# A change to a kernel

A Trainium2 kernel in Tile for eight cores. Each change is traced through the code before it is run; then its result is given, and at the end why.

## The inputs

From the reference program:

~~~python
kernel_name = 'mk_vit_tower_d1_tok_img512_r4_c966cf'
~~~

The reference program's inputs, by name, type and shape, before any split over the cores:

~~~text
x: bfloat16 [64, 3, 224, 224]
L0_tok_W: bfloat16 [128, 2352]
L0_tok_b: bfloat16 [128]
L0_tok_class_token: bfloat16 [1, 128]
L0_tok_pos_embed: bfloat16 [65, 128]
L0_attn_Wq: bfloat16 [128, 128]
L0_attn_bq: bfloat16 [128]
L0_attn_Wk: bfloat16 [128, 128]
L0_attn_bk: bfloat16 [128]
L0_attn_Wv: bfloat16 [128, 128]
L0_attn_bv: bfloat16 [128]
L0_attn_Wo: bfloat16 [128, 128]
L0_attn_bo: bfloat16 [128]
L0_ffn_ln_scale: bfloat16 [128]
L0_ffn_ln_bias: bfloat16 [128]
L0_ffn_shared_in_w: bfloat16 [512, 128]
L0_ffn_shared_out_w: bfloat16 [128, 256]
L0_ffn_shared_out_b: bfloat16 [128]
L0_ffn_expert_in_w: bfloat16 [512, 128]
L0_ffn_expert_out_weight: bfloat16 [8, 128, 256]
L0_ffn_expert_out_bias: bfloat16 [8, 128]
L0_ffn_group_gate_w: bfloat16 [2, 128]
L0_ffn_expert_gate_w: bfloat16 [8, 128]
L0_ffn_group_bias: bfloat16 [2]
L0_ffn_expert_bias: bfloat16 [8]
~~~

## The kernel

This version passes the check below.

~~~python
from concourse import mybir
import concourse.bass as bass
BF = mybir.dt.bfloat16
F32 = mybir.dt.float32
ALU = mybir.AluOpType
ACT = mybir.ActivationFunctionType
AX = mybir.AxisListType
LN_EPS = 1e-5
NI = 4
NW = 2
SEQ = 65
L = NI * SEQ
NP = NI * 64
H = NI // 2
def input_shard_spec():
    return {"x": (("core_a", "core_b", "hbm"), None, None, None)}
def kernel(tc, ins, outs):
    nc = tc.nc
    x = ins["x"]
    out = outs[0]
    V, S, G, T = nc.vector, nc.scalar, nc.gpsimd, nc.tensor
    with tc.sbuf_pool(name="const", bufs=1) as cp, \
            tc.sbuf_pool(name="work", bufs=2) as wp, \
            tc.psum_pool(name="pbig", bufs=2) as pbig, \
            tc.psum_pool(name="psml", bufs=4) as psml:
        def big(name):
            return pbig.tile([128, 2, 512], F32, name=name, tag="big")
        def sml(shape, dt, name):
            return psml.tile(shape, dt, name=name, tag="m")
        W = cp.tile([128, 128 * 56], BF, name="W")
        nc.sync.dma_start(out=W[:, :2352], in_=ins["L0_tok_W"][:, :])
        xt = [[cp.tile([128, H, 3584], BF, name=f"xt{w}{hf}") for hf in range(2)] for w in range(NW)]
        for w in range(NW):
            for hf in range(2):
                (V, G)[hf].memset(xt[w][hf][64 * hf + 32:64 * hf + 64].bitcast(F32), 0.0)
        def load_x(w, engs):
            k = 0
            for i in range(NI):
                hf, j = divmod(i, H)
                for c in range(3):
                    eng = engs[k % len(engs)]
                    k += 1
                    eng.dma_start(
                        out=xt[w][hf][64 * hf + 14 * c:64 * hf + 14 * (c + 1), j, :].rearrange("p (a b) -> p a b", a=8),
                        in_=x[w * NI + i, c].rearrange("(a p e) w -> p a (e w)", a=8, e=2))
        load_x(0, [nc.sync])
        load_x(1, [nc.sync])
        ident = cp.tile([128, 128], BF, name="ident")
        G.memset(ident[:], 0.0)
        G.affine_select(out=ident[:], in_=ident[:], compare_op=ALU.not_equal, fill=1.0, base=0,
                        pattern=[[-1, 128]], channel_multiplier=1)
        ones = cp.tile([128, 128], BF, name="ones")
        V.memset(ones[:], 1.0)
        wz = cp.tile([128, 512], BF, name="wz")
        V.memset(wz[:], 0.0)
        V.memset(W[:, 2352:3584].bitcast(F32), 0.0)
        V.memset(W[:, 3584 + 2352:].bitcast(F32), 0.0)
        vec = cp.tile([32, 128], BF, name="vec")
        V.memset(vec[:], 0.0)
        wu = big("wu")
        for k in range(10):
            T.matmul(wu[:, k % 2, :], lhsT=ones[:], rhs=wz[:], start=True, stop=True)
        pe = cp.tile([65, 128], BF, name="pe")
        G.dma_start(out=pe[:], in_=ins["L0_tok_pos_embed"][:, :])
        rows = ["L0_tok_b", None, "L0_attn_bq", "L0_attn_bk", "L0_attn_bv", "L0_attn_bo", "L0_ffn_ln_scale", "L0_ffn_ln_bias"]
        for r, n in enumerate(rows):
            src = ins["L0_tok_class_token"][:, :] if n is None else ins[n][:].unsqueeze(0)
            G.dma_start(out=vec[r:r + 1, :], in_=src)
        wqkvo = cp.tile([128, 4, 128], BF, name="wqkvo")
        for r, n in enumerate(["L0_attn_Wq", "L0_attn_Wk", "L0_attn_Wv", "L0_attn_Wo"]):
            G.dma_start(out=wqkvo[:, r, :], in_=ins[n][:, :])
        G.dma_start(out=vec[8:10, :], in_=ins["L0_ffn_group_gate_w"][:, :])
        G.dma_start(out=vec[10:18, :], in_=ins["L0_ffn_expert_gate_w"][:, :])
        grow = cp.tile([1, 10], BF, name="grow")
        G.dma_start(out=grow[:, 0:2], in_=ins["L0_ffn_group_bias"][:].unsqueeze(0))
        G.dma_start(out=grow[:, 2:10], in_=ins["L0_ffn_expert_bias"][:].unsqueeze(0))
        win = cp.tile([128, 2, 4, 128], BF, name="win")
        nc.sync.dma_start(out=win[:, 1], in_=ins["L0_ffn_expert_in_w"].rearrange("(a p) c -> p a c", p=128))
        nc.sync.dma_start(out=win[:, 0], in_=ins["L0_ffn_shared_in_w"].rearrange("(a p) c -> p a c", p=128))
        wex = cp.tile([128, 8, 256], BF, name="wex")
        nc.sync.dma_start(out=wex[:], in_=ins["L0_ffn_expert_out_weight"].rearrange("e c k -> c e k"))
        wso = cp.tile([128, 256], BF, name="wso")
        nc.sync.dma_start(out=wso[:], in_=ins["L0_ffn_shared_out_w"][:, :])
        eb = cp.tile([9, 128], BF, name="eb")
        G.dma_start(out=eb[0:8, :], in_=ins["L0_ffn_expert_out_bias"][:, :])
        G.dma_start(out=eb[8:9, :], in_=ins["L0_ffn_shared_out_b"][:].unsqueeze(0))
        S.preload_act_table_set("natural_log_exp_and_others")
        onem = cp.tile([128, 128], BF, name="onem")
        V.memset(onem[:], 1.0 / 128)
        onem32 = cp.tile([128, 128], F32, name="onem32")
        V.memset(onem32[:], 1.0 / 128)
        cmat = cp.tile([128, 128], BF, name="cmat")
        V.tensor_sub(cmat[:], ident[:], onem[:])
        cmat32 = cp.tile([128, 128], F32, name="cmat32")
        V.tensor_copy(cmat32[:], cmat[:])
        b16 = cp.tile([128, 8, 16], BF, name="b16")
        G.affine_select(out=b16[:], in_=ones[:].rearrange("p (a b) -> p a b", a=8), compare_op=ALU.is_ge, fill=0.0,
                        base=0, pattern=[[-16, 8], [0, 16]], channel_multiplier=1)
        G.affine_select(out=b16[:], in_=b16[:], compare_op=ALU.is_ge, fill=0.0,
                        base=15, pattern=[[16, 8], [0, 16]], channel_multiplier=-1)
        parm = cp.tile([128, 2], F32, name="parm")
        for p in range(2):
            V.reduce_sum(parm[:, p:p + 1], b16[:, p::2, 0], axis=AX.X)
        id64 = cp.tile([128, 64], BF, name="id64")
        V.tensor_add(id64[:], ident[:, 0:64], ident[:, 64:128])
        halfo = cp.tile([128, 2, 65], BF, name="halfo")
        V.memset(halfo[:], 0.0)
        V.memset(halfo[0:64, 0, :], 1.0)
        V.memset(halfo[64:128, 1, :], 1.0)
        oexp = cp.tile([65, 2, 2, 16], BF, name="oexp")
        V.memset(oexp[:], 0.0)
        for p in range(2):
            V.memset(oexp[:, p, p, :], 1.0)
        thr = cp.tile([128, 4, 4], F32, name="thr")
        V.memset(thr[:], -1e-37)
        G.affine_select(out=thr[:], in_=thr[:], compare_op=ALU.is_gt,
                        fill=0.0, base=0, pattern=[[1, 4], [-1, 4]], channel_multiplier=0)
        epsc = cp.tile([128, 3], F32, name="epsc")
        V.memset(epsc[:, 0:1], LN_EPS)
        V.memset(epsc[:, 1:2], LN_EPS * LN_EPS / (1.0 + LN_EPS))
        V.memset(epsc[:, 2:3], 1e-6)
        ones32 = cp.tile([1, 128], F32, name="ones32")
        V.memset(ones32[:], 1.0)
        vex = [cp.tile([65, 2, NI, 4, 2, 16], BF, name=f"vex{w}") for w in range(NW)]
        for w in range(NW):
            G.memset(vex[w][:], 0.0)
        hT = [cp.tile([128, NI, SEQ], F32, name=f"hT{w}") for w in range(NW)]
        hb = [cp.tile([128, NI, SEQ], BF, name=f"hb{w}") for w in range(NW)]
        h2 = [cp.tile([128, NP + (NI * NW if w == NW - 1 else 0)], F32, name=f"h2{w}") for w in range(NW)]
        qcm = cp.tile([128, 8], BF, name="qcm")
        cnt = []
        for w in range(NW):
            c_ = cp.tile([128, 3, 9], BF, name=f"cnt{w}")
            V.memset(c_[:, :, 8:9], 1.0)
            cnt.append(c_)
        mine = cp.tile([128, 5, 128], BF, name="mine")
        V.memset(mine[:, 4, :], 0.0)
        every = cp.tile([128, 8, 5, 128], BF, name="every")
        V.tensor_copy(W[:, 3584:3584 + 2352], W[:, 0:2352])
        WT = cp.tile([128, 56, 128], BF, name="WT")
        Wv = W[:].rearrange("p (m s) -> p m s", s=56)
        for g in range(7):
            pt = sml([128, 8, 128], BF, "pt")
            for u in range(8):
                T.transpose(pt[:, u, :], Wv[:, :, g * 8 + u], ident[:])
            if g % 2:
                S.copy(WT[:, g * 8:(g + 1) * 8, :], pt[:])
            else:
                V.tensor_copy(WT[:, g * 8:(g + 1) * 8, :], pt[:])
        def tokens_mm(w):
            tps = [sml([128, H, 64], F32, f"tok{hf}") for hf in range(2)]
            xv = [xt[w][hf][64 * hf:64 * hf + 64].rearrange("p i (a e x j) -> p i a e x j", a=8, e=2, x=8) for hf in range(2)]
            for s in range(56):
                for hf in range(2):
                    T.matmul(tps[hf][:].rearrange("p i (a x) -> p i a x", a=8), lhsT=WT[64 * hf:64 * hf + 64, s, :],
                             rhs=xv[hf][:, :, :, s // 28, :, s % 28], start=s == 0, stop=s == 55)
            return tps
        def tokens_out(w, tps):
            for dst in (hb[w], hT[w]):
                for hf in range(2):
                    V.scalar_tensor_tensor(out=dst[:, hf * H:(hf + 1) * H, 1:65], in0=tps[hf][:], scalar=colf[:, 0:1],
                                           in1=peT[:, 1:65].unsqueeze(1).broadcast_to([128, H, 64]), op0=ALU.add, op1=ALU.mult)
        tps0 = tokens_mm(0)
        pv = sml([128, 96], BF, "pv")
        T.transpose(pv[:, 0:32], vec[:, :], ident[0:32, 0:32])
        colf = cp.tile([128, 32], F32, name="colf")
        V.tensor_copy(colf[:], pv[:, 0:32])
        gT = cp.tile([128, 10], BF, name="gT")
        V.tensor_copy(gT[:], pv[:, 8:18])
        pv2 = sml([128, 66], BF, "pv2")
        T.transpose(pv2[:, 0:65], pe[:, :], ident[0:65, 0:65])
        peT = cp.tile([128, 65], BF, name="peT")
        V.tensor_copy(peT[:], pv2[:, 0:65])
        ccol = cp.tile([128, 1], F32, name="ccol")
        V.tensor_mul(ccol[:], colf[:, 1:2], peT[:, 0:1])
        for w in range(NW):
            V.tensor_copy(hT[w][:, :, 0], ccol[:].broadcast_to([128, NI]))
            V.tensor_copy(hb[w][:, :, 0], ccol[:].broadcast_to([128, NI]))
        wT = cp.tile([128, 4, 128], BF, name="wT")
        pt = sml([128, 4, 128], BF, "ptq")
        for r in range(4):
            T.transpose(pt[:, r, :], wqkvo[:, r, :], ident[:])
        S.copy(wT[:], pt[:, 0:4, :])
        bvb = cp.tile([128, 2], BF, name="bvb")
        V.tensor_copy(bvb[:, 0:1], colf[:, 4:5])
        V.tensor_copy(bvb[:, 1:2], colf[:, 7:8])
        bo2 = cp.tile([128, 1], F32, name="bo2")
        pb = sml([128, 16], F32, "pb")
        T.matmul(pb[:, 0:1], lhsT=wT[:, 3, :], rhs=bvb[:, 0:1], start=True, stop=True)
        V.tensor_add(bo2[:], pb[:, 0:1], colf[:, 5:6])
        ls2 = cp.tile([128, 1], F32, name="ls2")
        V.tensor_scalar_mul(ls2[:], colf[:, 6:7], (1.0 + LN_EPS) ** -0.5)
        gT32 = cp.tile([128, 10], F32, name="gT32")
        V.tensor_scalar_mul(gT32[:], colf[:, 8:18], ls2[:])
        pg = sml([1, 10], F32, "pg")
        T.matmul(pg[:], lhsT=bvb[:, 1:2], rhs=gT[:], start=True, stop=True)
        grow32 = cp.tile([1, 10], F32, name="grow32")
        V.tensor_add(grow32[:], pg[:], grow[:])
        tokens_out(0, tps0)
        def attention(w):
            last = w == NW - 1
            hbf = hb[w][:].rearrange("p i s -> p (i s)")
            hc = sml([128, L], F32, "hc")
            T.matmul(hc[:], lhsT=cmat[:], rhs=hbf, start=True, stop=True)
            sq = wp.tile([128, L], BF, name="sq")
            S.square(sq[:], hc[:])
            va = sml([128, L], F32, "va")
            T.matmul(va[:], lhsT=onem[:], rhs=sq[:], start=True, stop=True)
            rstd = wp.tile([128, L], F32, name="rstd")
            S.activation(rstd[:], va[:], ACT.Ln, bias=epsc[:, 0:1])
            S.activation(rstd[:], rstd[:], ACT.Exp, scale=-0.5)
            xn = wp.tile([128, NI, SEQ], BF, name="xn")
            xnf = xn[:].rearrange("p i s -> p (i s)")
            V.tensor_mul(xnf, hc[:], rstd[:])
            kp = sml([128, L], F32, "kp")
            T.matmul(kp[:], lhsT=wT[:, 1, :], rhs=xnf, start=True, stop=True)
            kr = wp.tile([128, NI, SEQ], BF, name="kr")
            krf = kr[:].rearrange("p i s -> p (i s)")
            V.tensor_scalar(krf, kp[:], colf[:, 3:4], 0.0, op0=ALU.add, op1=ALU.max)
            qp = sml([128, L], F32, "qp")
            T.matmul(qp[:], lhsT=wT[:, 0, :], rhs=xnf, start=True, stop=True)
            qr = wp.tile([128, L], BF, name="qr")
            S.activation(qr[:], qp[:], ACT.Relu, bias=colf[:, 2:3])
            ks = sml([128, L], F32, "ks")
            T.matmul(ks[:], lhsT=b16[:].rearrange("p a b -> p (a b)"), rhs=krf, start=True, stop=True)
            rk = wp.tile([128, L], F32, name="rk")
            S.activation(rk[:], ks[:], ACT.Ln, bias=epsc[:, 2:3])
            S.activation(rk[:], rk[:], ACT.Exp, scale=-1.0)
            kx = wp.tile([128, 2, NI, SEQ], BF, name="kx")
            for p in range(2):
                V.tensor_scalar_mul(kx[:, p].rearrange("p i s -> p (i s)"), krf, parm[:, p:p + 1])
            q = wp.tile([128, NI, SEQ], BF, name="q")
            qf = q[:].rearrange("p i s -> p (i s)")
            V.tensor_mul(qf, qr[:], rk[:])
            qx = wp.tile([128, NI, 2, 64], BF, name="qx")
            for p in range(2):
                V.tensor_scalar_mul(qx[:, :, p, :], q[:, :, 1:65], parm[:, p:p + 1])
            vp = sml([65, NI, 4, 2, 16], F32, "vp")
            for i in range(NI):
                T.matmul(vp[:, i].rearrange("p r a d -> p (r a d)"), lhsT=xn[:, i, :], rhs=wT[:, 2, :], start=True, stop=True)
            for p in range(2):
                S.copy(vex[w][:, p, :, :, p, :], vp[:, :, :, p, :])
            if w == 0:
                V.tensor_mul(qcm[:], b16[:, :, 0], q[:, 0, 0:1].broadcast_to([128, 8]))
            npair = NI // 2
            ngm = wp.tile([128, 4, npair, 2], BF, name="ngm")
            dg = [wp.tile([128, 2, npair, 2, 64], BF, name=f"dg{r2}") for r2 in range(2)]
            for r2 in range(2):
                s1 = big("s1")
                for i in range(NI):
                    pr, hf = divmod(i, 2)
                    for rr in range(2):
                        r = 2 * r2 + rr
                        T.matmul(s1[64 * hf:64 * hf + 64, rr, pr * 130:(pr + 1) * 130].rearrange("q (a s) -> q a s", a=2),
                                 lhsT=q[32 * r:32 * r + 32, i, 1:65], rhs=kx[32 * r:32 * r + 32, :, i, :], start=True, stop=True)
                V.tensor_reduce(ngm[:, 2 * r2:2 * r2 + 2].rearrange("q r b a -> q r (b a)"),
                                s1[:, :, 0:npair * 130].rearrange("q r (c s) -> q r c s", s=65),
                                axis=AX.X, op=ALU.max, negate=True)
                for pr in range(npair):
                    V.tensor_mul(dg[r2][:, :, pr],
                                 id64[:].unsqueeze(1).unsqueeze(1).broadcast_to([128, 2, 2, 64]),
                                 ngm[:, 2 * r2:2 * r2 + 2, pr, :].unsqueeze(3).broadcast_to([128, 2, 2, 64]))
            c1 = sml([8, NI, SEQ], F32, "c1")
            T.matmul(c1[:].rearrange("h i s -> h (i s)"), lhsT=qcm[:], rhs=krf, start=True, stop=True)
            ngc = wp.tile([8, NI], F32, name="ngc")
            V.tensor_reduce(ngc[:], c1[:], axis=AX.X, op=ALU.max, negate=True)
            dgc = wp.tile([8, NI, 8], BF, name="dgc")
            V.tensor_mul(dgc[:], ident[0:8, 0:8].unsqueeze(1).broadcast_to([8, NI, 8]), ngc[:].unsqueeze(2).broadcast_to([8, NI, 8]))
            P = wp.tile([65, 4, 2, NI, SEQ], BF, name="P")
            for r2 in range(2):
                st = big("st")
                stv = [st[0:65, rr, :].rearrange("s (i a q) -> s i a q", a=2, i=NI) for rr in range(2)]
                for i in range(NI):
                    for rr in range(2):
                        r = 2 * r2 + rr
                        T.matmul(stv[rr][:, i], lhsT=kr[32 * r:32 * r + 32, i, :], rhs=qx[32 * r:32 * r + 32, i],
                                 start=i == 0, stop=False, skip_group_check=True)
                for rr in range(2):
                    for i in range(NI):
                        pr, hf = divmod(i, 2)
                        T.matmul(stv[rr][:, i], lhsT=halfo[:, hf, :], rhs=dg[r2][:, rr, pr], start=False, stop=i == NI - 1,
                                 skip_group_check=True)
                    S.activation(P[:, 2 * r2 + rr, :, :, 1:65], stv[rr].rearrange("s i a q -> s a i q"), ACT.Exp)
            sc = sml([65, NI, 8], F32, "sc")
            for i in range(NI):
                T.matmul(sc[:, i, :], lhsT=kr[:, i, :], rhs=qcm[:], start=True, stop=False, skip_group_check=True)
                T.matmul(sc[:, i, :], lhsT=ones[0:8, 0:65], rhs=dgc[:, i, :], start=False, stop=True, skip_group_check=True)
            S.activation(P[:, :, :, :, 0].rearrange("s r a i -> s (r a) i"), sc[:].rearrange("s i h -> s h i"), ACT.Exp)
            den = sml([128, NI, SEQ], F32, "den")
            av = sml([128, NI, SEQ], F32, "av")
            for p in range(2):
                for r in range(4):
                    T.matmul(den[32 * r:32 * r + 32], lhsT=oexp[:, p].rearrange("s a d -> s (a d)"), rhs=P[:, r, p],
                             start=p == 0, stop=p == 1, tile_position=(0, 32 * r), skip_group_check=True)
            for i in range(NI):
                for p in range(2):
                    for r in range(4):
                        T.matmul(av[32 * r:32 * r + 32, i, :], lhsT=vex[w][:, p, i, r].rearrange("s a d -> s (a d)"), rhs=P[:, r, p, i, :],
                                 start=p == 0, stop=p == 1, tile_position=(0, 32 * r), skip_group_check=True)
            rd = wp.tile([128, L], F32, name="rd")
            S.activation(rd[:], den[:].rearrange("p i s -> p (i s)"), ACT.Ln)
            S.activation(rd[:], rd[:], ACT.Exp, scale=-1.0)
            at = wp.tile([128, NI, SEQ], BF, name="at")
            atf = at[:].rearrange("p i s -> p (i s)")
            V.tensor_mul(atf, av[:].rearrange("p i s -> p (i s)"), rd[:])
            op = sml([128, NI, SEQ], F32, "op")
            T.matmul(op[:].rearrange("p i s -> p (i s)"), lhsT=wT[:, 3, :], rhs=atf, start=True, stop=True)
            V.scalar_tensor_tensor(out=h2[w][:, 0:NP].rearrange("p (i s) -> p i s", i=NI), in0=op[:, :, 1:65], scalar=bo2[:],
                                   in1=hT[w][:, :, 1:65], op0=ALU.add, op1=ALU.add)
            V.scalar_tensor_tensor(out=h2[NW - 1][:, NP + w * NI:NP + (w + 1) * NI], in0=op[:, :, 0], scalar=bo2[:],
                                   in1=hT[w][:, :, 0], op0=ALU.add, op1=ALU.add)
        def ffn(w):
            last = w == NW - 1
            M = NP + (NI * NW if last else 0)
            hc2 = sml([128, M], F32, "hc2")
            T.matmul(hc2[:], lhsT=cmat32[:], rhs=h2[w][:], start=True, stop=True)
            sq2 = wp.tile([128, M], F32, name="sq2")
            S.square(sq2[:], hc2[:])
            va2 = sml([128, M], F32, "va2")
            T.matmul(va2[:], lhsT=onem32[:], rhs=sq2[:], start=True, stop=True)
            h2b = wp.tile([128, M], BF, name="h2b")
            G.tensor_copy(h2b[:], h2[w][:])
            rs2 = wp.tile([128, M], F32, name="rs2")
            S.activation(rs2[:], va2[:], ACT.Ln, bias=epsc[:, 1:2])
            e_ = S.activation(rs2[:], rs2[:], ACT.Exp, scale=-0.5)
            if last:
                with tc.issue_after(e_.ins if hasattr(e_, "ins") else e_):
                    S.preload_act_table_set("exp_and_others")
            V.tensor_mul(rs2[:], hc2[:], rs2[:])
            fl = wp.tile([128, M], BF, name="fl")
            V.tensor_scalar(fl[:], rs2[:], ls2[:], colf[:, 7:8], op0=ALU.mult, op1=ALU.add)
            tt = [(slice(0, NP, 2), 128), (slice(1, NP, 2), 128)]
            if last:
                tt.append((slice(NP, M), NI * NW))
            nt = len(tt)
            lg = sml([128, 3, 10], F32, "lg")
            if last:
                V.memset(lg[:, 2, :], 0.0)
            gg = [None, None]
            def swiglu(u):
                b = big("b")
                a = big("a")
                for j in range(2):
                    T.matmul(a[:, j, 0:M], lhsT=winT[:, 4 * u + j, :], rhs=fl[:], start=True, stop=True)
                for j in range(2):
                    T.matmul(b[:, j, 0:M], lhsT=winT[:, 4 * u + 2 + j, :], rhs=fl[:], start=True, stop=True)
                th = wp.tile([128, 2, M], F32, name="th")
                sg = wp.tile([128, 2, M], BF, name="sg")
                ab = wp.tile([128, 2, M], BF, name="ab")
                g_ = wp.tile([128, 2, M], BF, name=f"g{u}")
                bs = wp.tile([128, 2, M], BF, name="bs")
                S.copy(bs[:], b[:, :, 0:M])
                if last:
                    S.activation(sg[:], a[:, :, 0:M], ACT.Tanh, scale=0.5)
                    V.tensor_mul(ab[:], a[:, :, 0:M], bs[:])
                    V.scalar_tensor_tensor(out=g_[:], in0=sg[:], scalar=1.0, in1=ab[:], op0=ALU.add, op1=ALU.mult)
                else:
                    S.activation(th[:], a[:, :, 0:M], ACT.Exp, scale=-1.0)
                    V.tensor_mul(ab[:], a[:, :, 0:M], bs[:])
                    V.tensor_scalar(th[:], th[:], 1.0, 1e18, op0=ALU.add, op1=ALU.min)
                    S.activation(th[:], th[:], ACT.Ln, scale=0.5)
                    S.activation(sg[:], th[:], ACT.Exp, scale=-1.0)
                    V.tensor_mul(g_[:], sg[:], ab[:])
                gg[u] = g_
            for t, (sl, m) in enumerate(tt):
                T.matmul(lg[0:m, t, :], lhsT=rs2[:, sl], rhs=gT32[:], start=True, stop=False, skip_group_check=True)
                T.matmul(lg[0:m, t, :], lhsT=ones32[0:1, 0:m], rhs=grow32[:], start=False, stop=True, skip_group_check=True)
            swiglu(1)
            lgs = wp.tile([128, nt, 10], F32, name="lgs")
            V.tensor_copy(lgs[:], lg[:, 0:nt, :])
            ev = lgs[:, :, 2:10].rearrange("p t (g e) -> p t g e", g=2)
            ind = wp.tile([128, nt, 2], F32, name="ind")
            V.tensor_tensor(ind[:, :, 0], lgs[:, :, 0], lgs[:, :, 1], ALU.is_ge)
            V.tensor_tensor(ind[:, :, 1], lgs[:, :, 1], lgs[:, :, 0], ALU.is_gt)
            m1 = wp.tile([128, nt, 2], F32, name="m1")
            V.tensor_reduce(m1[:], ev, axis=AX.X, op=ALU.max)
            ex = wp.tile([128, nt, 2, 4], F32, name="ex")
            V.tensor_sub(ex[:], ev, m1[:].unsqueeze(3).broadcast_to([128, nt, 2, 4]))
            S.activation(ex[:], ex[:], ACT.Exp)
            rank = wp.tile([128, nt * 2, 4], F32, name="rank")
            gm = wp.tile([128, nt * 2, 4, 4], F32, name="gm")
            ec = wp.tile([128, nt * 2, 4], F32, name="ec")
            G.tensor_copy(ec[:].rearrange("p (t g) e -> p t g e", g=2), ev)
            ej = ec[:].unsqueeze(2).broadcast_to([128, nt * 2, 4, 4])
            ei = ec[:].unsqueeze(3).broadcast_to([128, nt * 2, 4, 4])
            G.tensor_sub(gm[:], ej, ei)
            V.tensor_tensor(gm[:], gm[:], thr[:].unsqueeze(1).broadcast_to([128, nt * 2, 4, 4]), ALU.is_gt)
            V.tensor_reduce(rank[:], gm[:], axis=AX.X, op=ALU.add)
            cw = cnt[w]
            indb = ind[:].unsqueeze(3).broadcast_to([128, nt, 2, 4])
            rk4 = rank[:].rearrange("p (t g) e -> p t g e", g=2)
            cwv = cw[:, 0:nt, 0:8].rearrange("p t (g e) -> p t g e", g=2)
            V.scalar_tensor_tensor(out=cwv, in0=rk4, scalar=2.0, in1=indb, op0=ALU.is_lt, op1=ALU.mult)
            wz2 = wp.tile([128, 2, nt, 2, 4], F32, name="wz2")
            V.tensor_mul(wz2[:, 0], ex[:], indb)
            V.tensor_mul(wz2[:, 1], ex[:], cwv)
            zd = wp.tile([128, 2, nt], F32, name="zd")
            V.tensor_reduce(zd[:].rearrange("p k t -> p (k t)"), wz2[:].rearrange("p k t g e -> p (k t) (g e)"), axis=AX.X, op=ALU.add)
            d = wp.tile([128, nt], F32, name="d")
            V.scalar_tensor_tensor(out=d[:], in0=zd[:, 0], scalar=1e-8, in1=zd[:, 1], op0=ALU.mult, op1=ALU.add)
            V.reciprocal(d[:], d[:])
            comb = wp.tile([128, nt, 8], F32, name="comb")
            V.tensor_mul(comb[:], wz2[:, 1].rearrange("p t g e -> p t (g e)"), d[:].unsqueeze(2).broadcast_to([128, nt, 8]))
            cT = wp.tile([9, 3, 128], BF, name="cT")
            pc = sml([9, 3, 128], BF, "pc")
            for t, (sl, m) in enumerate(tt):
                T.transpose(pc[:, t, 0:m], cw[0:m, t, :], ident[0:m, 0:m])
            V.tensor_copy(cT[:, 0:2, :], pc[:, 0:2, :])
            if last:
                V.tensor_copy(cT[:, 2, 0:NI * NW], pc[:, 2, 0:NI * NW])
            prs = []
            for t, (sl, m) in enumerate(tt):
                y = big("y").rearrange("p a (e c) -> p (a e) c", e=4)
                for e4 in range(2):
                    for kc in range(2):
                        T.matmul(y[0:m, 4 * e4:4 * e4 + 4, :], lhsT=gg[1][:, kc, sl], rhs=exT[:, kc, 4 * e4:4 * e4 + 4, :],
                                 start=kc == 0, stop=kc == 1)
                pr_ = wp.tile([128, 8, 128], BF, name=f"pr{t}")
                ne = 5
                V.tensor_mul(pr_[0:m, 0:ne], y[0:m, 0:ne], comb[0:m, t, 0:ne].unsqueeze(2).broadcast_to([m, ne, 128]))
                for e in range(ne, 8):
                    S.mul(pr_[0:m, e, :], y[0:m, e, :], comb[0:m, t, e:e + 1])
                prs.append(pr_)
                if t == 0:
                    swiglu(0)
            for t, (sl, m) in enumerate(tt):
                f = sml([128, 128], F32, "f")
                T.matmul(f[0:m], lhsT=h2b[:, sl], rhs=ident[:], start=True, stop=False)
                T.matmul(f[0:m], lhsT=cT[:, t, 0:m], rhs=eb[:], start=False, stop=False)
                for kc in range(2):
                    T.matmul(f[0:m], lhsT=gg[0][:, kc, sl], rhs=soT[:, kc, :], start=False, stop=False)
                for e in range(8):
                    T.matmul(f[0:m], lhsT=ident[0:m, 0:m], rhs=prs[t][0:m, e, :], start=False, stop=e == 7)
                dst = mine[0:m, 4, :] if t == 2 else mine[:, 2 * w + t, :]
                if t % 2:
                    V.tensor_copy(dst, f[0:m])
                else:
                    S.copy(dst, f[0:m])
        attention(0)
        tps1 = tokens_mm(1)
        tokens_out(1, tps1)
        winT = cp.tile([128, 8, 128], BF, name="winT")
        pt = sml([128, 8, 128], BF, "pt")
        for r in range(8):
            T.transpose(pt[:, r, :], win[:, r // 4, r % 4, :], ident[:])
        for u in range(2):
            S.copy(winT[:, 4 * u:4 * u + 2], pt[:, 4 * u:4 * u + 2])
            S.mul(winT[:, 4 * u + 2:4 * u + 4], pt[:, 4 * u + 2:4 * u + 4], 0.5)
        soT = cp.tile([128, 2, 128], BF, name="soT")
        exT = cp.tile([128, 2, 8, 128], BF, name="exT")
        for kc in range(2):
            pt = sml([128, 8, 128], BF, "pt")
            for e in range(8):
                T.transpose(pt[:, e, :], wex[:, e, kc * 128:(kc + 1) * 128], ident[:])
            S.copy(exT[:, kc], pt[:])
        pt = sml([128, 8, 128], BF, "pt")
        for r in range(2):
            T.transpose(pt[:, r, :], wso[:, r * 128:(r + 1) * 128], ident[:])
        S.copy(soT[:], pt[:, 0:2, :])
        attention(1)
        ffn(0)
        ffn(1)
        with tc.collective(replica_groups=[list(range(8))], shared_outs=[every[:]], sems=1) as cc:
            (recv,) = cc.sems
            cc.remote_dma_broadcast_einops(every[:], mine[:], remote_sem=recv, repeat="R p a f -> S p R a f")
            cc.wait_inc(recv, 16, acquire=[every[:]])
        ov = out.rearrange("(r b) s c -> r b s c", r=8)
        for w in range(NW):
            for i in range(NI):
                b = w * NI + i
                (nc.sync if b % 2 else S).dma_start(
                    out=ov[:, b, 1:65, :].rearrange("r (p e) c -> p r (e c)", e=2),
                    in_=every[32 * i:32 * i + 32, :, 2 * w:2 * w + 2, :].rearrange("p r a c -> p r (a c)"))
        nc.sync.dma_start(out=ov[:, :, 0, :].rearrange("r b c -> b r c"), in_=every[0:8, :, 4, :])
~~~

## The check

Each version is built for the chip and then run in the instruction-level simulator with its race detector on. The run must end, and the outputs must be finite and agree with the reference within bounds. A version can fail by a data race, a semaphore race, a deadlock, NaN or inf, wrong values, a read of memory that it has not written, or a refusal by the build. The simulator fills memory that was never written with NaN and refuses most reads of bytes that still belong to an earlier tile. Tile gives a tile its slot at its first write; tiles of one tag take their slots in the order in which the code first writes them, while other ready work may be reordered; a deadlock over slots is found when the kernel is built. The race detector takes semaphore waits and drains, with what follows from them, as order. Queue order serves between TensorE's matmuls and transposes, except in the row-tile case below; on another engine it does not order a compute instruction's write after an earlier compute instruction's read, whatever the distance. It also counts as data races, when nothing orders them, two engines on one PSUM bank and 32-partition quadrant, reads included; two matmuls from different row tiles of one tiling mode into one bank and quadrant; and two Pool instructions in which different Q7 cores both read or both write the same 16 partitions, the cores being counted from each operand's start partition. A wait on an engine's compute instruction covers its earlier compute instructions. Most reads of SBUF or PSUM bytes last written under another tensor's name are refused, padding included.

## Change 1, to the kernel above

~~~diff
--- before.py
+++ after.py
@@ -21,18 +21,13 @@
     V, S, G, T = nc.vector, nc.scalar, nc.gpsimd, nc.tensor
     with tc.sbuf_pool(name="const", bufs=1) as cp, \
             tc.sbuf_pool(name="work", bufs=2) as wp, \
-            tc.psum_pool(name="pbig", bufs=2) as pbig, \
-            tc.psum_pool(name="psml", bufs=4) as psml:
-        def big(name):
-            return pbig.tile([128, 2, 512], F32, name=name, tag="big")
+            tc.psum_pool(name="ptok", bufs=1) as ptok, \
+            tc.psum_pool(name="psml", bufs=6) as psml:
         def sml(shape, dt, name):
             return psml.tile(shape, dt, name=name, tag="m")
         W = cp.tile([128, 128 * 56], BF, name="W")
         nc.sync.dma_start(out=W[:, :2352], in_=ins["L0_tok_W"][:, :])
         xt = [[cp.tile([128, H, 3584], BF, name=f"xt{w}{hf}") for hf in range(2)] for w in range(NW)]
-        for w in range(NW):
-            for hf in range(2):
-                (V, G)[hf].memset(xt[w][hf][64 * hf + 32:64 * hf + 64].bitcast(F32), 0.0)
         def load_x(w, engs):
             k = 0
             for i in range(NI):
@@ -45,21 +40,21 @@
                         in_=x[w * NI + i, c].rearrange("(a p e) w -> p a (e w)", a=8, e=2))
         load_x(0, [nc.sync])
         load_x(1, [nc.sync])
+        ones = cp.tile([128, 128], BF, name="ones")
+        V.memset(ones[:], 1.0)
+        wz = cp.tile([128, 512], BF, name="wz")
+        V.memset(wz[:].bitcast(F32), 0.0)
+        vec = cp.tile([32, 128], BF, name="vec")
+        V.memset(vec[:], 0.0)
+        V.memset(W[:, 2352:3584].bitcast(F32), 0.0)
+        V.memset(W[:, 3584 + 2352:].bitcast(F32), 0.0)
         ident = cp.tile([128, 128], BF, name="ident")
         G.memset(ident[:], 0.0)
         G.affine_select(out=ident[:], in_=ident[:], compare_op=ALU.not_equal, fill=1.0, base=0,
                         pattern=[[-1, 128]], channel_multiplier=1)
-        ones = cp.tile([128, 128], BF, name="ones")
-        V.memset(ones[:], 1.0)
-        wz = cp.tile([128, 512], BF, name="wz")
-        V.memset(wz[:], 0.0)
-        V.memset(W[:, 2352:3584].bitcast(F32), 0.0)
-        V.memset(W[:, 3584 + 2352:].bitcast(F32), 0.0)
-        vec = cp.tile([32, 128], BF, name="vec")
-        V.memset(vec[:], 0.0)
-        wu = big("wu")
-        for k in range(10):
-            T.matmul(wu[:, k % 2, :], lhsT=ones[:], rhs=wz[:], start=True, stop=True)
+        wu = ptok.tile([128, 512], F32, name="wu", tag="tok0")
+        for k in range(9):
+            T.matmul(wu[:], lhsT=ones[:], rhs=wz[:], start=True, stop=True)
         pe = cp.tile([65, 128], BF, name="pe")
         G.dma_start(out=pe[:], in_=ins["L0_tok_pos_embed"][:, :])
         rows = ["L0_tok_b", None, "L0_attn_bq", "L0_attn_bk", "L0_attn_bv", "L0_attn_bo", "L0_ffn_ln_scale", "L0_ffn_ln_bias"]
@@ -148,11 +143,11 @@
             else:
                 V.tensor_copy(WT[:, g * 8:(g + 1) * 8, :], pt[:])
         def tokens_mm(w):
-            tps = [sml([128, H, 64], F32, f"tok{hf}") for hf in range(2)]
-            xv = [xt[w][hf][64 * hf:64 * hf + 64].rearrange("p i (a e x j) -> p i a e x j", a=8, e=2, x=8) for hf in range(2)]
+            tps = [ptok.tile([128, H, 64], F32, name=f"tok{hf}", tag=f"tok{hf}") for hf in range(2)]
+            xv = [xt[w][hf][64 * hf:64 * hf + 42].rearrange("p i (a e x j) -> p i a e x j", a=8, e=2, x=8) for hf in range(2)]
             for s in range(56):
                 for hf in range(2):
-                    T.matmul(tps[hf][:].rearrange("p i (a x) -> p i a x", a=8), lhsT=WT[64 * hf:64 * hf + 64, s, :],
+                    T.matmul(tps[hf][:].rearrange("p i (a x) -> p i a x", a=8), lhsT=WT[64 * hf:64 * hf + 42, s, :],
                              rhs=xv[hf][:, :, :, s // 28, :, s % 28], start=s == 0, stop=s == 55)
             return tps
         def tokens_out(w, tps):
@@ -234,32 +229,28 @@
             V.tensor_mul(qf, qr[:], rk[:])
             qx = wp.tile([128, NI, 2, 64], BF, name="qx")
             for p in range(2):
-                V.tensor_scalar_mul(qx[:, :, p, :], q[:, :, 1:65], parm[:, p:p + 1])
+                G.tensor_scalar_mul(qx[:, :, p, :], q[:, :, 1:65], parm[:, p:p + 1])
             vp = sml([65, NI, 4, 2, 16], F32, "vp")
             for i in range(NI):
                 T.matmul(vp[:, i].rearrange("p r a d -> p (r a d)"), lhsT=xn[:, i, :], rhs=wT[:, 2, :], start=True, stop=True)
             for p in range(2):
-                S.copy(vex[w][:, p, :, :, p, :], vp[:, :, :, p, :])
+                V.tensor_copy(vex[w][:, p, :, :, p, :], vp[:, :, :, p, :])
             if w == 0:
                 V.tensor_mul(qcm[:], b16[:, :, 0], q[:, 0, 0:1].broadcast_to([128, 8]))
             npair = NI // 2
-            ngm = wp.tile([128, 4, npair, 2], BF, name="ngm")
-            dg = [wp.tile([128, 2, npair, 2, 64], BF, name=f"dg{r2}") for r2 in range(2)]
-            for r2 in range(2):
-                s1 = big("s1")
+            dgs = []
+            for r in range(4):
+                s1 = sml([128, npair, 2, SEQ], F32, "s1")
                 for i in range(NI):
                     pr, hf = divmod(i, 2)
-                    for rr in range(2):
-                        r = 2 * r2 + rr
-                        T.matmul(s1[64 * hf:64 * hf + 64, rr, pr * 130:(pr + 1) * 130].rearrange("q (a s) -> q a s", a=2),
-                                 lhsT=q[32 * r:32 * r + 32, i, 1:65], rhs=kx[32 * r:32 * r + 32, :, i, :], start=True, stop=True)
-                V.tensor_reduce(ngm[:, 2 * r2:2 * r2 + 2].rearrange("q r b a -> q r (b a)"),
-                                s1[:, :, 0:npair * 130].rearrange("q r (c s) -> q r c s", s=65),
-                                axis=AX.X, op=ALU.max, negate=True)
-                for pr in range(npair):
-                    V.tensor_mul(dg[r2][:, :, pr],
-                                 id64[:].unsqueeze(1).unsqueeze(1).broadcast_to([128, 2, 2, 64]),
-                                 ngm[:, 2 * r2:2 * r2 + 2, pr, :].unsqueeze(3).broadcast_to([128, 2, 2, 64]))
+                    T.matmul(s1[64 * hf:64 * hf + 64, pr], lhsT=q[32 * r:32 * r + 32, i, 1:65],
+                             rhs=kx[32 * r:32 * r + 32, :, i, :], start=True, stop=True)
+                ngm = wp.tile([128, npair, 2], BF, name=f"ngm{r}")
+                V.tensor_reduce(ngm[:], s1[:], axis=AX.X, op=ALU.max, negate=True)
+                dg = wp.tile([128, npair, 2, 64], BF, name=f"dg{r}")
+                V.tensor_mul(dg[:].rearrange("q b a s -> q (b a) s"), id64[:].unsqueeze(1).broadcast_to([128, 4, 64]),
+                             ngm[:].rearrange("q b a -> q (b a)").unsqueeze(2).broadcast_to([128, 4, 64]))
+                dgs.append(dg)
             c1 = sml([8, NI, SEQ], F32, "c1")
             T.matmul(c1[:].rearrange("h i s -> h (i s)"), lhsT=qcm[:], rhs=krf, start=True, stop=True)
             ngc = wp.tile([8, NI], F32, name="ngc")
@@ -267,20 +258,19 @@
             dgc = wp.tile([8, NI, 8], BF, name="dgc")
             V.tensor_mul(dgc[:], ident[0:8, 0:8].unsqueeze(1).broadcast_to([8, NI, 8]), ngc[:].unsqueeze(2).broadcast_to([8, NI, 8]))
             P = wp.tile([65, 4, 2, NI, SEQ], BF, name="P")
-            for r2 in range(2):
-                st = big("st")
-                stv = [st[0:65, rr, :].rearrange("s (i a q) -> s i a q", a=2, i=NI) for rr in range(2)]
+            sts = []
+            for r in range(4):
+                st = sml([65, NI, 2, 64], F32, "st")
+                sts.append(st)
                 for i in range(NI):
-                    for rr in range(2):
-                        r = 2 * r2 + rr
-                        T.matmul(stv[rr][:, i], lhsT=kr[32 * r:32 * r + 32, i, :], rhs=qx[32 * r:32 * r + 32, i],
-                                 start=i == 0, stop=False, skip_group_check=True)
-                for rr in range(2):
-                    for i in range(NI):
-                        pr, hf = divmod(i, 2)
-                        T.matmul(stv[rr][:, i], lhsT=halfo[:, hf, :], rhs=dg[r2][:, rr, pr], start=False, stop=i == NI - 1,
-                                 skip_group_check=True)
-                    S.activation(P[:, 2 * r2 + rr, :, :, 1:65], stv[rr].rearrange("s i a q -> s a i q"), ACT.Exp)
+                    T.matmul(st[:, i], lhsT=kr[32 * r:32 * r + 32, i, :], rhs=qx[32 * r:32 * r + 32, i],
+                             start=i == 0, stop=False, skip_group_check=True)
+            for r in range(4):
+                for i in range(NI):
+                    pr, hf = divmod(i, 2)
+                    T.matmul(sts[r][:, i], lhsT=halfo[:, hf, :], rhs=dgs[r][:, pr], start=False, stop=i == NI - 1,
+                             skip_group_check=True)
+                S.activation(P[:, r, :, :, 1:65], sts[r][:].rearrange("s i a q -> s a i q"), ACT.Exp)
             sc = sml([65, NI, 8], F32, "sc")
             for i in range(NI):
                 T.matmul(sc[:, i, :], lhsT=kr[:, i, :], rhs=qcm[:], start=True, stop=False, skip_group_check=True)
@@ -338,29 +328,25 @@
                 V.memset(lg[:, 2, :], 0.0)
             gg = [None, None]
             def swiglu(u):
-                b = big("b")
-                a = big("a")
+                g_ = wp.tile([128, 2, M], BF, name=f"g{u}")
                 for j in range(2):
-                    T.matmul(a[:, j, 0:M], lhsT=winT[:, 4 * u + j, :], rhs=fl[:], start=True, stop=True)
-                for j in range(2):
-                    T.matmul(b[:, j, 0:M], lhsT=winT[:, 4 * u + 2 + j, :], rhs=fl[:], start=True, stop=True)
-                th = wp.tile([128, 2, M], F32, name="th")
-                sg = wp.tile([128, 2, M], BF, name="sg")
-                ab = wp.tile([128, 2, M], BF, name="ab")
-                g_ = wp.tile([128, 2, M], BF, name=f"g{u}")
-                bs = wp.tile([128, 2, M], BF, name="bs")
-                S.copy(bs[:], b[:, :, 0:M])
-                if last:
-                    S.activation(sg[:], a[:, :, 0:M], ACT.Tanh, scale=0.5)
-                    V.tensor_mul(ab[:], a[:, :, 0:M], bs[:])
-                    V.scalar_tensor_tensor(out=g_[:], in0=sg[:], scalar=1.0, in1=ab[:], op0=ALU.add, op1=ALU.mult)
-                else:
-                    S.activation(th[:], a[:, :, 0:M], ACT.Exp, scale=-1.0)
-                    V.tensor_mul(ab[:], a[:, :, 0:M], bs[:])
-                    V.tensor_scalar(th[:], th[:], 1.0, 1e18, op0=ALU.add, op1=ALU.min)
-                    S.activation(th[:], th[:], ACT.Ln, scale=0.5)
-                    S.activation(sg[:], th[:], ACT.Exp, scale=-1.0)
-                    V.tensor_mul(g_[:], sg[:], ab[:])
+                    a = sml([128, M], F32, "a")
+                    T.matmul(a[:], lhsT=winT[:, 4 * u + j, :], rhs=fl[:], start=True, stop=True)
+                    b = sml([128, M], F32, "b")
+                    T.matmul(b[:], lhsT=winT[:, 4 * u + 2 + j, :], rhs=fl[:], start=True, stop=True)
+                    th = wp.tile([128, M], F32, name="th")
+                    sg = wp.tile([128, M], BF, name="sg")
+                    ab = wp.tile([128, M], BF, name="ab")
+                    if last:
+                        S.activation(sg[:], a[:], ACT.Tanh, scale=0.5)
+                        V.scalar_tensor_tensor(out=ab[:], in0=sg[:], scalar=1.0, in1=a[:], op0=ALU.add, op1=ALU.mult)
+                    else:
+                        S.activation(th[:], a[:], ACT.Exp, scale=-1.0)
+                        V.tensor_scalar(th[:], th[:], 1.0, 1e18, op0=ALU.add, op1=ALU.min)
+                        S.activation(th[:], th[:], ACT.Ln, scale=0.5)
+                        S.activation(sg[:], th[:], ACT.Exp, scale=-1.0)
+                        V.tensor_mul(ab[:], sg[:], a[:])
+                    V.tensor_mul(g_[:, j], ab[:], b[:])
                 gg[u] = g_
             for t, (sl, m) in enumerate(tt):
                 T.matmul(lg[0:m, t, :], lhsT=rs2[:, sl], rhs=gT32[:], start=True, stop=False, skip_group_check=True)
@@ -410,16 +396,18 @@
                 V.tensor_copy(cT[:, 2, 0:NI * NW], pc[:, 2, 0:NI * NW])
             prs = []
             for t, (sl, m) in enumerate(tt):
-                y = big("y").rearrange("p a (e c) -> p (a e) c", e=4)
+                ys = []
                 for e4 in range(2):
+                    y = sml([128, 4, 128], F32, "y")
+                    ys.append(y)
                     for kc in range(2):
-                        T.matmul(y[0:m, 4 * e4:4 * e4 + 4, :], lhsT=gg[1][:, kc, sl], rhs=exT[:, kc, 4 * e4:4 * e4 + 4, :],
+                        T.matmul(y[0:m], lhsT=gg[1][:, kc, sl], rhs=exT[:, kc, 4 * e4:4 * e4 + 4, :],
                                  start=kc == 0, stop=kc == 1)
                 pr_ = wp.tile([128, 8, 128], BF, name=f"pr{t}")
-                ne = 5
-                V.tensor_mul(pr_[0:m, 0:ne], y[0:m, 0:ne], comb[0:m, t, 0:ne].unsqueeze(2).broadcast_to([m, ne, 128]))
-                for e in range(ne, 8):
-                    S.mul(pr_[0:m, e, :], y[0:m, e, :], comb[0:m, t, e:e + 1])
+                V.tensor_mul(pr_[0:m, 0:4], ys[0][0:m], comb[0:m, t, 0:4].unsqueeze(2).broadcast_to([m, 4, 128]))
+                V.tensor_mul(pr_[0:m, 4], ys[1][0:m, 0], comb[0:m, t, 4:5].broadcast_to([m, 128]))
+                for e in range(5, 8):
+                    S.mul(pr_[0:m, e, :], ys[1][0:m, e - 4, :], comb[0:m, t, e:e + 1])
                 prs.append(pr_)
                 if t == 0:
                     swiglu(0)
~~~

### Trace

1. Hunks in diff order.
 - Pools: `pbig` (bufs=2, two banks each) goes; `ptok` (bufs=1, tags `tok0`, `tok1`) comes; `psml` goes from 4 to 6 slots; `big` is gone.
 - The `xt` memsets are removed.
 - `ones`, `wz`, `vec`, `W` memsets move before `ident`; `wz` is cleared through a F32 bitcast.
 - `wu` becomes `[128, 512]` on tag `tok0`, with 9 matmuls.
 - `tokens_mm`: the tiles move to `ptok`, and the contraction is 42 rows instead of 64.
 - `qx` moves from VectorE to Pool, and the `vex` copies from ScalarE to VectorE.
 - `s1`, `ngm`, `dg`: one tile per r.
 - `st`: four `sml` tiles, in two loops.
 - `swiglu`: per-j `a` and `b`, with the product reordered.
 - `y`: two `sml` tiles per t.

2. PSUM space. `ptok` holds two tags of one slot, each padded to a bank: 2 banks. `psml` holds one tag of 6 slots. The largest tile is `st`, 4·2·64·4 = 2048 bytes; `y` is 4·128·4 = 2048; `pt` is 8·128·2 = 2048; `wu` is 2048. The total is 8 banks of 8, so it fits. The old uses of `big` were `wu`, `s1`, `st`, `a`/`b` and `y`; all are replaced, and no `stv`, `rr` or `r2` is left in the changed blocks.

3. Does a matmul now read unwritten `xt` rows? `load_x` writes `64 * hf + 14 * c` to `64 * hf + 14 * (c + 1)` for c = 0, 1, 2, which is rows 0..41 for hf=0 and 64..105 for hf=1. `xv` takes `64 * hf:64 * hf + 42`, exactly these. i=0 gives (hf, j) = (0, 0), i=1 gives (0, 1), i=3 gives (1, 1), so both j are written. The unwritten rows are read nowhere. Closed.

4. Is the dropped part of the contraction zero? `W` columns 2352..3583 are zero, and 2352 = 42·56. With the view `(m s)`, s=56, m = 42..63 is zero, and the second half repeats this from m=64. `WT` rows 42..63 and 106..127 were therefore zeros, and the sum over 42 rows is the same sum. The operands start at partitions 0 and 64, two of the legal row starts that the Trainium skill gives in its TensorE page. 42 rows from 64 end at 105, inside the half starting at 64. Both operands start together.

5. Do the two row tiles of `tokens_mm` share a bank? hf=0 writes `tok0` and hf=1 writes `tok1`, different tags and so different banks. At s=0 `start` clears and the matmul covers all 128 columns; s=1..54 add; s=55 stops. `wu` used the `tok0` slot with a full-array matmul. `tok0`'s first matmul needs `WT`, written by VectorE and ScalarE copies of transposes issued on PE after the `wu` matmuls, so a semaphore chain also orders them. For w=1, `tok0` and `tok1` wait for `tokens_out(0)`, which reads `tps0` and precedes `attention(0)` in the code. No cycle.

6. Early memsets. `wz[:].bitcast(F32)` is 256 words over the same bytes, and zero is zero in both types. `ones` is ready before `b16` reads it, and `vec` before the DMAs that fill rows 0..17. The dependencies are tracked by Tile; only the order of independent instructions moved.

7. `G.tensor_scalar_mul(qx[:, :, p, :], q[:, :, 1:65], parm[:, p:p + 1])`: all three are SBUF tiles, so Pool's lack of a PSUM port does not bite. `q` is written by VectorE before, `parm` by `V.reduce_sum`. The two Pool instructions start at partition 0 in every operand, so core k keeps partitions 16k..16k+15 in both, and no two cores meet. The p=0 and p=1 outputs are disjoint. The readers of `qx` are the `st` matmuls, and the semaphores come from Tile.

8. `V.tensor_copy(vex[w][:, p, :, :, p, :], vp[:, :, :, p, :])`: shape `[65, 4, 4, 16]` on both sides, PSUM to SBUF. The cells outside were zeroed by `G.memset(vex[w][:], 0.0)`, which Tile orders as an overlapping write. Closed.

9. `s1` per r. r=0, i=0 writes rows 0..63, pr=0, and i=1 rows 64..127, pr=0; i=2 and i=3 do pr=1; r=3 repeats from rows 96..127 of `q` and `kx`. All 128×2×2×65 values are written. Each matmul is a single group, so a `start` that clears bits of a finished column does no harm, because only bits are cleared and not data (PSUM page of the Trainium skill). Could two row tiles meet in one bank? One tile takes one r, so one row tile per live bank. A reused slot waits for `V.tensor_reduce` on the earlier `s1`, which itself waits for that tile's matmuls.

10. `ngm` `[128, 2, 2]` takes the max over 65, as before. `dg` flattened is `[128, 4, 64]` against `id64` broadcast to the same. Names `dg0..dg3` and `ngm0..ngm3` are distinct, and a tag follows the name. `dgs` hold four live tiles under four tags. Closed.

11. `st` accumulation. For r, i=0 has `start=True` and clears the bank on quadrants 0..2 (65 rows); i=1..3 find clear bits and overwrite their own columns. The second loop adds `halfo` products at i=0..3. Each bank gets row tile r first and then full-array matmuls, a different tiling mode, so not two row tiles of one mode. The groups do not share a bank, so no `start` clears another's bits. `sts[r][:, i]` is `[65, 2, 64]` against `dgs[r][:, pr]` `[128, 2, 64]`. The Exp writes `P[:, r, :, :, 1:65]` in order a, i, q. Correct.

12. Can slots deadlock in `attention`? Four `st` are live until their Exp, which needs `dgs`, made from `s1` tiles first written earlier. `vp`, the `s1` tiles and `c1` come before and are released by VectorE without a later slot. `sc` makes five, then `den`; `av` takes slots freed by an Exp. `den` waits on all of `P`, whose sources `st` and `sc` precede it. `hc` waits on the newer `va`, and the six slots hold both; no other older tile waits on a newer one.

13. `swiglu`. First writes run a0, b0, a1, b1 with `lg` older; `lg` needs only its matmuls and the `lgs` copy. `b` is released by the `g_` product, which needs `a` only. Five slots at most are needed at once. In `last`: (1 + tanh(a/2))·a·b with `winT` halved for b gives a·sigmoid(a)·b. Otherwise: Ln(0.5·(1+e^-a)), then Exp of its negative, gives 2·sigmoid, times a, times b/2: equal. VectorE's two-PSUM-input limit: `in0=sg` is SBUF with `in1=a` PSUM; `ab` SBUF with `b` PSUM. One each. `th`, `sg`, `ab` are allocated per j with two buffers. `g_[:, j]` for j=0, 1 fills `g_` before `gg[u][:, kc, sl]` is read.

14. `y`. e4=0 fills `ys[0]`, e4=1 `ys[1]`, two matmuls each, `[m, 4, 128]`. Experts 0..3 come from `ys[0]`, 4 from `ys[1][0:m, 0]`, 5..7 from `ys[1]` at 1..3; matches. The operand `comb[0:m, t, 4:5].broadcast_to([m, 128])` has the right shape. Do VectorE and ScalarE read `ys[1]`'s bank at once? The pair is within one tensor, and Tile's bank tracker serializes two engines on one bank. Slots: two `y` are released by products needing `comb`, which comes from the older `lg`; `pc` is also older. `swiglu(0)` then takes its four.

15. Weighing. SBUF shrinks or stays level: `bs` is gone, `th`, `sg`, `ab` halve, and `dg` has the same total. The riskiest new access is the 42-row matmul over `xt` without its memsets; the three 14-row DMAs per half close it together with the zero columns of `W`. The next is the six-slot tag with four `st` live, closed by the order in step 12. No fault was met, so the forecast is that this version passes, with leftover doubt on the builder's acceptance of a 42-row operand at partition 64 and of the Pool multiply.

Verdict before the run: it passes the check (chance of passing: 87 in 100).

### Result

The version passed the check.

## Why change 1 passed

A near version was refused by the build:

~~~text
AssertionError: tensor_tensor: in0 and in1 cannot both be in PSUM; an instruction reads at most one non-scalar input from PSUM (copy one to SBUF first)
~~~

From that version to this one:

~~~diff
--- before.py
+++ after.py
@@ -340,13 +340,12 @@
                     if last:
                         S.activation(sg[:], a[:], ACT.Tanh, scale=0.5)
-                        V.tensor_mul(ab[:], a[:], b[:])
-                        V.scalar_tensor_tensor(out=g_[:, j], in0=sg[:], scalar=1.0, in1=ab[:], op0=ALU.add, op1=ALU.mult)
+                        V.scalar_tensor_tensor(out=ab[:], in0=sg[:], scalar=1.0, in1=a[:], op0=ALU.add, op1=ALU.mult)
                     else:
                         S.activation(th[:], a[:], ACT.Exp, scale=-1.0)
-                        V.tensor_mul(ab[:], a[:], b[:])
                         V.tensor_scalar(th[:], th[:], 1.0, 1e18, op0=ALU.add, op1=ALU.min)
                         S.activation(th[:], th[:], ACT.Ln, scale=0.5)
                         S.activation(sg[:], th[:], ACT.Exp, scale=-1.0)
-                        V.tensor_mul(g_[:, j], sg[:], ab[:])
+                        V.tensor_mul(ab[:], sg[:], a[:])
+                    V.tensor_mul(g_[:, j], ab[:], b[:])
                 gg[u] = g_
             for t, (sl, m) in enumerate(tt):
~~~

The place most likely to break was the VectorE work in `swiglu`. The change splits `a` and `b` into separate `sml` tiles, both in PSUM, and removes `bs`, the SBUF copy of `b` that the earlier kernel made with `S.copy(bs[:], b[:, :, 0:M])`. Without that copy, a direct `a` times `b` takes two PSUM tensors.

The near version did this in both arms with `V.tensor_mul(ab[:], a[:], b[:])`, and the build refused it: "in0 and in1 cannot both be in PSUM". The PSUM page of the Trainium skill gives the rule too: a VectorE instruction may take at most one tensor input from PSUM, and a second is read as zeros with no error.

The version that passes multiplies in two steps. `sg`, in SBUF, meets `a` in `V.scalar_tensor_tensor(out=ab[:], in0=sg[:], ...)` or `V.tensor_mul(ab[:], sg[:], a[:])`. Then `V.tensor_mul(g_[:, j], ab[:], b[:])` pairs SBUF `ab` with PSUM `b`. The product is the same up to rounding.

The removed `xt` memsets also hold: the matmuls now read 42 rows per half, exactly the rows that three 14-row DMAs per image write.

On a chip. No chip run of this version is shown, and a pass in the simulator leaves that open.

The trace in hindsight. The forecast was right. Step 13 decided it: it named the limit of one PSUM input and checked both products, "One each". Step 3 closed the unwritten `xt` rows.

One count is off: step 15 speaks of "the three 14-row DMAs per half", but `load_x` issues three per image and so six per half tile; the rows covered are still the 42 of step 3. The sizes in step 15 hold: per partition the old `dg` pair held 2·2·2·64 = 512 elements per tile, 1024 for two, and the new four hold 2·2·64 = 256 each, also 1024; `th`, `sg` and `ab` do halve.

The result settles step 15's doubts: the build accepted 42 rows from partition 64 and the Pool multiply with a pointer scalar.

To carry over. When a change drops an SBUF copy of a PSUM tile, check each VectorE instruction that used the copy for a second PSUM tensor input, and look for an order of products that keeps one factor in SBUF.
